# A change to a kernel

A Trainium2 kernel in Tile. Each change is traced through the code before it is run; then its result is given, and at the end why.

## The reference

~~~python
import numpy as np
import jax
import jax.numpy as jnp
def _softmax(x, axis=-1):
    return jax.nn.softmax(x, axis=axis)
def _gelu(x):
    return jax.nn.gelu(x, approximate=True)
def _silu(x):
    return jax.nn.silu(x)
def _sigmoid(x):
    return jax.nn.sigmoid(x)
def _layernorm(x, axis=-1, eps=1e-5):
    m = jnp.mean(x, axis=axis, keepdims=True)
    v = jnp.var(x, axis=axis, keepdims=True)
    return (x - m) / jnp.sqrt(v + eps)
def _scatter_add(tgt, idx, src, axis=0):
    return tgt.at[idx].add(src)
def _segment_sum(src, seg, n):
    return jax.ops.segment_sum(src, seg, n)
kernel_name = 'mk_conv_preact_d2_conv_nchw256_f5fdcb'
def setup_inputs(seed: int = 0):
    np.random.seed(seed)
    _w = jnp.asarray
    def _rec_inputs():
        import jax
        import jax.numpy as jnp
        _gk = jax.random.key(seed)
        x = -0.0002023 + 1 * jax.random.normal(jax.random.fold_in(_gk, 1), (8, 256, 56, 56), jnp.float32)
        return x
    x = _rec_inputs()
    def _L0_conv_setup():
        import jax, jax.numpy as jnp
        import numpy as np
        K = 7
        PAD = 3
        G = 16
        key = jax.random.key(seed)
        ks = jax.random.split(key, 5)
        B, C, H, W = (8, 256, 56, 56)
        Cr = C // 4
        return {'x': jax.random.normal(ks[0], (B, C, H, W), dtype=jnp.float32), 'w_reduce': jax.random.normal(ks[1], (Cr, C), dtype=jnp.float32) * 0.05, 'b_reduce': jax.random.normal(ks[2], (Cr,), dtype=jnp.float32) * 0.05, 'w_span': jax.random.normal(ks[3], (K * K * G, Cr), dtype=jnp.float32) * 0.05, 'b_span': jax.random.normal(ks[4], (K * K * G,), dtype=jnp.float32) * 0.05}
    _L0_conv_all = _L0_conv_setup()
    _L0_conv_in = {k: v for k, v in _L0_conv_all.items() if k in ('w_reduce', 'b_reduce', 'w_span', 'b_span', )}
    del _L0_conv_all
    def _L1_conv_setup():
        import jax, jax.numpy as jnp
        import numpy as np
        from jax import lax
        BN_EPS = 1e-05
        def ternary_quantize(x):
            mx, mn = (jnp.max(x), jnp.min(x))
            lo = mn + (mx - mn) / 3
            hi = mx - (mx - mn) / 3
            return jnp.where(x < lo, -1.0, jnp.where(x > hi, 1.0, 0.0)).astype(x.dtype)
        def noised_tri_conv(x, w):
            tw = w - jnp.mean(w)
            tq = ternary_quantize(tw)
            out = lax.conv_general_dilated(x, tq, window_strides=(1, 1), padding=((1, 1), (1, 1)), dimension_numbers=('NCHW', 'OIHW', 'NCHW'))
            center = tq[:, :, 1, 1]
            extra = lax.stop_gradient(jnp.einsum('bchw,oc->bohw', x, center))
            return out + extra
        def batch_norm_train(x, gamma, beta):
            mean = jnp.mean(x, axis=(0, 2, 3), keepdims=True)
            var = jnp.var(x, axis=(0, 2, 3), keepdims=True)
            xhat = (x - mean) * lax.rsqrt(var + BN_EPS)
            return xhat * gamma[None, :, None, None] + beta[None, :, None, None]
        key = jax.random.key(seed)
        k = jax.random.split(key, 7)
        C = 256
        x = jax.random.normal(k[0], (16, C, 56, 56), dtype=jnp.float32)
        w1 = jax.random.normal(k[1], (C, C, 3, 3), dtype=jnp.float32) * 0.05
        w2 = jax.random.normal(k[2], (C, C, 3, 3), dtype=jnp.float32) * 0.05
        g1 = jax.random.uniform(k[3], (C,), dtype=jnp.float32, minval=0.5, maxval=1.5)
        b1 = jax.random.normal(k[4], (C,), dtype=jnp.float32) * 0.1
        g2 = jax.random.uniform(k[5], (C,), dtype=jnp.float32, minval=0.5, maxval=1.5)
        b2 = jax.random.normal(k[6], (C,), dtype=jnp.float32) * 0.1
        return {'x': x, 'w1': w1, 'w2': w2, 'g1': g1, 'b1': b1, 'g2': g2, 'b2': b2}
    _L1_conv_all = _L1_conv_setup()
    _L1_conv_in = {k: v for k, v in _L1_conv_all.items() if k in ('w1', 'w2', 'g1', 'b1', 'g2', 'b2', )}
    del _L1_conv_all
    return {
        "x": x,
        "L0_conv_w_reduce": _L0_conv_in["w_reduce"],
        "L0_conv_b_reduce": _L0_conv_in["b_reduce"],
        "L0_conv_w_span": _L0_conv_in["w_span"],
        "L0_conv_b_span": _L0_conv_in["b_span"],
        "L1_conv_w1": _L1_conv_in["w1"],
        "L1_conv_w2": _L1_conv_in["w2"],
        "L1_conv_g1": _L1_conv_in["g1"],
        "L1_conv_b1": _L1_conv_in["b1"],
        "L1_conv_g2": _L1_conv_in["g2"],
        "L1_conv_b2": _L1_conv_in["b2"],
    }
def reference(x, L0_conv_w_reduce, L0_conv_b_reduce, L0_conv_w_span, L0_conv_b_span, L1_conv_w1, L1_conv_w2, L1_conv_g1, L1_conv_b1, L1_conv_g2, L1_conv_b2):
    import jax
    import jax.numpy as jnp
    def _L0_conv_ref(x, w_reduce, b_reduce, w_span, b_span):
        import jax, jax.numpy as jnp
        import numpy as np
        K = 7
        PAD = 3
        G = 16
        B, C, H, W = x.shape
        ker = jnp.einsum('bchw,oc->bohw', x, w_reduce) + b_reduce[None, :, None, None]
        ker = jnp.einsum('bchw,oc->bohw', ker, w_span) + b_span[None, :, None, None]
        ker = ker.reshape(B, G, 1, K * K, H, W)
        xp = jnp.pad(x, ((0, 0), (0, 0), (PAD, PAD), (PAD, PAD)))
        patches = jnp.stack([xp[:, :, i:i + H, j:j + W] for i in range(K) for j in range(K)], axis=2)
        patches = patches.reshape(B, G, C // G, K * K, H, W)
        out = (ker * patches).sum(axis=3)
        return out.reshape(B, C, H, W)
    def _L1_conv_ref(x, w1, w2, g1, b1, g2, b2):
        import jax, jax.numpy as jnp
        import numpy as np
        from jax import lax
        BN_EPS = 1e-05
        def ternary_quantize(x):
            mx, mn = (jnp.max(x), jnp.min(x))
            lo = mn + (mx - mn) / 3
            hi = mx - (mx - mn) / 3
            return jnp.where(x < lo, -1.0, jnp.where(x > hi, 1.0, 0.0)).astype(x.dtype)
        def noised_tri_conv(x, w):
            tw = w - jnp.mean(w)
            tq = ternary_quantize(tw)
            out = lax.conv_general_dilated(x, tq, window_strides=(1, 1), padding=((1, 1), (1, 1)), dimension_numbers=('NCHW', 'OIHW', 'NCHW'))
            center = tq[:, :, 1, 1]
            extra = lax.stop_gradient(jnp.einsum('bchw,oc->bohw', x, center))
            return out + extra
        def batch_norm_train(x, gamma, beta):
            mean = jnp.mean(x, axis=(0, 2, 3), keepdims=True)
            var = jnp.var(x, axis=(0, 2, 3), keepdims=True)
            xhat = (x - mean) * lax.rsqrt(var + BN_EPS)
            return xhat * gamma[None, :, None, None] + beta[None, :, None, None]
        out1 = noised_tri_conv(x, w1)
        out1 = batch_norm_train(out1, g1, b1)
        out1 = jax.nn.relu(out1)
        out2 = noised_tri_conv(out1, w2)
        out2 = batch_norm_train(out2, g2, b2)
        return jax.nn.relu(out1 + out2)
    def _gn(v, G=32, eps=1e-5):
        B_, C_, H_, W_ = v.shape
        g = v.reshape(B_, G, C_ // G, H_, W_)
        m = jnp.mean(g, axis=(2, 3, 4), keepdims=True)
        s = jnp.var(g, axis=(2, 3, 4), keepdims=True)
        return ((g - m) / jnp.sqrt(s + eps)).reshape(v.shape)
    def _ln_c(v, eps=1e-6):
        m = jnp.mean(v, axis=1, keepdims=True)
        s = jnp.var(v, axis=1, keepdims=True)
        return (v - m) / jnp.sqrt(s + eps)
    def _ln_t(v, eps=1e-5):
        m = jnp.mean(v, axis=-1, keepdims=True)
        s = jnp.var(v, axis=-1, keepdims=True)
        return (v - m) / jnp.sqrt(s + eps)
    def _to_tokens(v):
        B_, C_, H_, W_ = v.shape
        return v.reshape(B_, C_, H_ * W_).transpose(0, 2, 1)
    def _from_tokens(t, like):
        B_, C_, H_, W_ = like.shape
        return t.transpose(0, 2, 1).reshape(B_, C_, H_, W_)
    x = x + _L0_conv_ref(_gn(x), L0_conv_w_reduce, L0_conv_b_reduce, L0_conv_w_span, L0_conv_b_span)
    x = x + _L1_conv_ref(_gn(x), L1_conv_w1, L1_conv_w2, L1_conv_g1, L1_conv_b1, L1_conv_g2, L1_conv_b2)
    return x
~~~

## The kernel

This version passes the check below. Parts that the changes do not touch are left out, as marked.

~~~python
# ... lines 1 to 5 stand in the diff
from concourse._compat import with_exitstack
F32 = mybir.dt.float32
F32R = mybir.dt.float32r
AF = mybir.ActivationFunctionType
ALU = mybir.AluOpType
AX = mybir.AxisListType
PSUM = bass.MemoryType.PSUM
DRAM = bass.MemoryType.DRAM
SBUF = bass.MemoryType.SB
P = 128
B, C, H, W = 8, 256, 56, 56
HW = H * W
CT = C // P
K, PAD, G = 7, 3, 16
KK = K * K
CR = C // 4
GN_EPS = 1e-5
BN_EPS = 1e-5
CH = P // 2
NCQ = C // CH
GQ = G // NCQ
GP = GQ // 2
HH = H // 2
NHW = HH * W
PY, PX = 3, 8
TY, TX = 10, W // PX
NP = PY * PX
NT = 2 * (TY - 1) * TX
NE = 2 * TX
QY, QX = PY + K - 1, PX + K - 1
NQ = QY * QX
LEAD = (PY - 1) * QX + PX - 1
WL = LEAD + NQ
NK = 4
NX = TX - NK
HQ = TY * PY + K - 1
RP = NK * P
SR = HH // 4
# ... lines 44 to 49 stand in the diff
NCB = 4
NC = NHW // NCB
WT = 6
HT = H // 4 // 2
HR = 4 * HT
NH = HR * W
NM = HT * W
RAW = HR + 1
WP = W + 2
# ... lines 59 to 66 stand in the diff
    ctx: ExitStack, tc: tile.TileContext,
    x, x_around, w_red, b_red, w_line, b_tile, w1, w2, g1, b1, g2, b2, grp, ident, half, side, out,
):
    nc = tc.nc
    out = out.rearrange("b c h w -> b c (h w)")
    const = ctx.enter_context(tc.tile_pool(name="const", bufs=1))
    small = ctx.enter_context(tc.tile_pool(name="small", bufs=2))
    dram = ctx.enter_context(tc.tile_pool(name="dram", bufs=1, space=DRAM))
    def scratch(name):
        return [[dram.tile([P, HW], F32, tag=f"{name}_{b}_{t}", name=f"{name}_{b}_{t}")
                 for t in range(CT)] for b in range(B)]
    x1_d, y1_d, y2_d = scratch("x1d"), scratch("y1d"), scratch("y2d")
    wq_d = [dram.tile([P, QS * CT * 3 * C], F32, tag=f"wqd{i}", name=f"wqd{i}") for i in range(2)]
    xt_d = [[dram.tile([HQ * QX, RP], F32, tag=f"xtd{i}_{c}", name=f"xtd{i}_{c}")
# ... lines 81 to 83 left out
    def loaded(shape, name, src):
        t_ = const_tile(shape, name)
        nc.scalar.dma_start(t_, src)
        return t_
    grp_sb = loaded([P, P], "grp_sb", grp)
    g1_sb, b1_sb, g2_sb, b2_sb = (
        loaded([P, CT], name + "_sb", src)
        for name, src in (("g1", g1), ("b1", b1), ("g2", g2), ("b2", b2)))
    st1, st2 = (const_tile([P, CT, 2, 2 * B + 2], name) for name in ("st1", "st2"))
    nc1, nc2 = (const_tile([P, CT], name) for name in ("nc1", "nc2"))
    mv2 = const_tile([P, B, NCQ, 2], "mv2")
    gn2h = const_tile([P, B, NCQ, 2], "gn2h")
    gn2 = const_tile([P, B, CT, 2], "gn2")
    def rstd_of(var, eps, name):
        n = var.shape[1]
        ve = small.tile([P, n], F32, tag=f"rs_ve{n}", name=f"ve_{name}")
        nc.vector.tensor_scalar(ve, var, eps, None, ALU.add)
# ... lines 101 to 105 left out
        nc.vector.tensor_tensor(e, r0, ve, ALU.mult)
        nc.vector.tensor_tensor(e, e, r0, ALU.mult)
        nc.vector.tensor_scalar(e, e, -0.5, 1.5, ALU.mult, ALU.add)
        r = small.tile([P, n], F32, tag=f"rs_r{n}", name=f"r_{name}")
        nc.vector.tensor_tensor(r, r0, e, ALU.mult)
# ... lines 111 to 113 left out
    def group_norm_params(mv, dst, psum_tile, name):
        n = mv.shape[1]
        ps = psum_tile(f"gnp_{name}")
        nc.tensor.matmul(ps[:, :2 * n], grp_sb, mv.rearrange("p n s -> p (n s)"),
                         start=True, stop=True)
        yield
# ... lines 120 to 122 left out
        nc.vector.tensor_tensor(d, mv[:, :, 0], gm[:, :, 0], ALU.subtract)
        nc.vector.tensor_tensor(d, d, d, ALU.mult)
        yield
        ps2 = psum_tile(f"gnp2_{name}")
        nc.tensor.matmul(ps2[:, :n], grp_sb, d, start=True, stop=True)
        yield
        var = small.tile([P, n], F32, tag=f"gn_var{n}", name=f"var_{name}")
        nc.vector.tensor_tensor(var, ps2[:, :n], gm[:, :, 1], ALU.add)
        rs = rstd_of(var, GN_EPS, name)
        nc.vector.tensor_copy(dst[:, :, 0], rs)
        nc.vector.scalar_tensor_tensor(dst[:, :, 1], gm[:, :, 0], -1.0, rs, ALU.mult, ALU.mult)
    def batch_norm_params(stats, shift, gamma, beta, name):
        mv = small.tile([P, CT, 2], F32, tag="bn_mv", name=f"bmv_{name}")
        nc.vector.tensor_reduce(mv, stats, AX.X, ALU.add)
        nc.vector.tensor_scalar(mv, mv, 1.0 / (B * HW), None, ALU.mult)
        d = small.tile([P, CT], F32, tag="bn_d", name=f"bd_{name}")
        nc.vector.tensor_tensor(d, mv[:, :, 0], mv[:, :, 0], ALU.mult)
        nc.vector.tensor_tensor(mv[:, :, 1], mv[:, :, 1], d, ALU.subtract)
        nc.vector.tensor_tensor(mv[:, :, 0], mv[:, :, 0], shift, ALU.subtract)
        rs = rstd_of(mv[:, :, 1], BN_EPS * SCALE * SCALE, name)
        sc = const_tile([P, CT], f"sc_{name}")
        nc.vector.tensor_tensor(sc, rs, gamma, ALU.mult)
        bi = const_tile([P, CT], f"bi_{name}")
# ... lines 146 to 183 stand in the diff
        yield
        ps = psum_tile(f"all_{name}")
        nc.tensor.transpose(ps[:, :2], v[:2, P:2 * P], transposer[:2, :2])
        ex = col(2)
        nc.vector.tensor_copy(ex, ps[:, :2])
# ... lines 189 to 242 stand in the diff
        return w
    def load(i, n, src_d):
        b, h = n // 2, n % 2
        raws = []
        for t in range(CT):
            raw = rawp.tile([P, RAW * W], F32, tag=f"raw{t}", name=f"raw{i}_{n}_{t}")
# ... lines 249 to 252 left out
    def conv_phase(i, begun, src_d, norm, stats, shift, dst_d, follow):
        wq, raws = begun
        def temp(name, tag, bufs):
            return tmpp.tile([P, CT, HT * WP], F32, tag=tag, bufs=bufs, name=name)
        def transform(n, raws, out):
# ... lines 258 to 260 left out
            for f in (2, 0, 1, 3):
# ... lines 262 to 264 left out
                for t in range(CT):
# ... lines 266 to 270 left out
            def lin(dst, x, c, y):
                nc.vector.scalar_tensor_tensor(dst, x, c, y, ALU.mult, ALU.add)
            def keep(k, r):
                hi, lo = (planes.tile([P, CT, HT * WP], F32R, tag=f"pl{j}",
                                      name=f"pl{i}_{n}_{k}_{j}") for j in range(2))
                nc.scalar.copy(hi, r)
                nc.vector.tensor_tensor(lo, r, hi.bitcast(F32), ALU.subtract)
                out[k] = [v.rearrange("p t (r w) -> p t r w", w=WP) for v in (hi, lo)]
            def tmp(name):
                return temp(f"{name}{i}_{n}", "ta", 4)
            def res(k):
                return temp(f"r{k}{i}_{n}", "tr", 4)
# ... lines 283 to 285 left out
            yield
# ... lines 287 to 301 left out
            nc.vector.scalar_tensor_tensor(r, u, 0.5, v, ALU.mult, ALU.subtract)
            keep(4, r)
            yield
# ... lines 305 to 309 left out
            yield
# ... lines 311 to 315 left out
            yield
        def statistics(n, y):
            if n == 0:
                mv = small.tile([P, CT, 2], F32, tag="sh_mv", name=f"sh_mv{i}")
                for to in range(CT):
                    st = small.tile([P, 6], F32, tag=f"sh_st{to}", name=f"sh_st{i}_{to}")
                    nc.vector.bn_stats(st, y[:, to, :NM])
                    nc.vector.bn_aggr(mv[:, to, :], st)
                nc.vector.tensor_scalar(shift, mv[:, :, 0], -1.0, None, ALU.mult)
            yield from sums(n, [y[:, to] for to in range(CT)])
        def sums(n, ys):
            for to, v in enumerate(ys):
                for j, f in enumerate((AF.Identity, AF.Square)):
                    dummy = wk.tile([P, NH], F32, tag="dummy", name=f"dummy{i}_{n}_{to}_{j}")
                    if len(v.shape) > 2:
                        dst = dummy[:, :v.shape[1] * v.shape[2]].rearrange(
                            "p (r w) -> p r w", w=v.shape[2])
                    else:
                        dst = dummy
                    nc.scalar.activation(dst, v, f, bias=shift[:, to:to + 1],
                                         accum_out=stats[:, to, j, n:n + 1])
                    yield
        def last_rows(n, y, k0, m):
            for _ in sums(n, [y[:, to].rearrange("p (r k) -> p r k", k=4 * W)
                              [:, :, k0 * W:(k0 + m) * W] for to in range(CT)]):
                pass
        done = iter(())
        nxt, begun = {}, ({}, None)
# ... lines 344 to 349 stand in the diff
            more = n + 1 < 2 * B
            steps = transform(n + 1, raws, nxt) if more else iter(())
            next(steps, None)
            final = n == 2 * B - 1
            if n + 2 < 2 * B:
                raws = load(i, n + 2, src_d)
            elif not final and follow:
                begun = {}, load(i + 1, 0, dst_d)
            y = wk.tile([P, CT, NH], F32, tag="y", bufs=2, name=f"y{i}_{n}")
            yr = [y.rearrange("p o (r k w) -> p o k r w", k=4, w=W)[:, :, k] for k in range(4)]
            def row_of(k, x, c, z, op):
                for to in range(CT):
                    nc.vector.scalar_tensor_tensor(yr[k][:, to], x[:, to], c, z[:, to],
                                                   ALU.mult, op)
            def half(name):
                return wk.tile([P, CT, HT, W], F32, tag=name, name=f"{name}{i}_{n}")
            m = {}
            for k in ORDER:
                ps = ps_c.tile([P, CT, 512], F32, tag="conv", name=f"c{i}_{n}_{k}")
                for to in range(CT):
                    c, last = 0, CT * 3 * 2 - 1
                    for part in cur[k]:
                        for t in range(CT):
                            for dx in range(3):
                                nc.tensor.matmul(
                                    ps[:, to, :NM], wq[k][:, t, dx, to * P:(to + 1) * P],
                                    part[:, t, :, dx:dx + W], start=(c == 0), stop=(c == last))
                                c += 1
                if final and follow:
                    begun[0][k] = weights(i + 1, k)
                m[k] = ps[:, :, :NM].rearrange("p o (r w) -> p o r w", w=W)
                next(done, None)
# ... lines 382 to 384 left out
                if k == 2:
                    s, d = half("s"), half("d")
                    nc.vector.tensor_tensor(s, m[1], e, ALU.add)
                    nc.vector.tensor_tensor(d, m[1], e, ALU.subtract)
                elif k == 4:
                    s2, d2 = half("s2"), half("d2")
                    nc.vector.tensor_tensor(s2, m[3], e, ALU.add)
                    nc.vector.tensor_tensor(d2, m[3], e, ALU.subtract)
                    nc.vector.tensor_tensor(yr[1], d2, d, ALU.subtract)
                    row_of(2, s2, 2.0, s, ALU.subtract)
                    for z, z2, c in ((s, s2, 0.5), (d, d2, 4.0)):
                        flat, flat2 = (v.rearrange("p o r w -> p (o r w)") for v in (z, z2))
                        nc.vector.scalar_tensor_tensor(flat, flat2, c, flat,
                                                       ALU.mult, ALU.subtract)
                    if final:
                        last_rows(n, y, 1, 2)
                elif k == 0:
                    row_of(0, m[0], 1.5, s, ALU.add)
                    if final:
                        last_rows(n + 1, y, 0, 1)
                elif k == 5:
                    row_of(3, m[5], 6.0, d, ALU.add)
                    if final:
                        last_rows(n + 2, y, 3, 1)
                next(steps, None)
# ... lines 410 to 416 stand in the diff
        ps_p = ph1.enter_context(tc.tile_pool(name="ps_p", bufs=2, space=PSUM))
        ps_a = ph1.enter_context(tc.tile_pool(name="ps_a", bufs=2, space=PSUM))
        def ps_tile(name):
            return ps_p.tile([P, 2, 512], F32, tag="ps", name=name)
        def ps_one(name):
            return ps_a.tile([P, 512], F32, tag="pt", name=name)
        def ps_flat(name):
            return ps_tile(name).rearrange("p a f -> p (a f)")
        apool = ph1.enter_context(tc.tile_pool(name="apool", bufs=1))
        early = ph1.enter_context(tc.tile_pool(name="early", bufs=1))
# ... lines 427 to 432 stand in the diff
            part = slice(j * NHW // 2, (j + 1) * NHW // 2)
            nc.sync.dma_start(xs[b, c][:, part], x[b, c, :, part])
        def gn1_stats(b, c, j):
            if j == 0:
                gst1[c] = small.tile([P, NCB, 6], F32, tag="gn_st", name=f"st_{b}_{c}")
# ... lines 438 to 442 left out
        def params(b):
            dst = small.tile([P, NCQ, 2], F32, tag="gn1", name=f"gn1_{b}")
            yield from group_norm_params(mvs.pop(b), dst, ps_one, f"a{b}")
            for c in range(NCQ):
                nc.vector.tensor_scalar(
                    wrn[:, c, :].rearrange("p (i r) -> p i r", i=2),
                    wr[:, c, :].unsqueeze(1).to_broadcast([P, 2, CR]),
                    dst[:, c, 0:1], None, ALU.mult)
            edge = small.tile([P, 2, NCQ], F32, tag="gn1e", name=f"gn1e_{b}")
            for j in range(2):
                nc.vector.tensor_scalar(edge[:, j], dst[:, :, 1], side_sb[:, j:j + 1], None, ALU.mult)
            prm[b], prm_edge[b] = dst, edge
            yield
            ps = ps_one(f"br_{b}")
            for c in range(NCQ):
                for i in range(2):
                    nc.tensor.matmul(ps[i * CR:(i + 1) * CR, :1], wr[:CH, c, :], dst[:CH, c, 1:2],
                                     start=(c == 0), stop=(c == NCQ - 1))
            yield
            nc.vector.tensor_tensor(brn, br, ps[:, :1], ALU.add)
        def gn2_params(b0, b1):
            yield from group_norm_params(
                mv2[:, b0:b1].rearrange("p b t s -> p (b t) s"),
                gn2h[:, b0:b1].rearrange("p b t s -> p (b t) s"), ps_one, f"gn2_{b0}")
            for h in range(2):
                rows = slice(h * CH, (h + 1) * CH)
# ... lines 469 to 474 left out
        def fixed(shape, name, src=None, pool=fix):
            t_ = pool.tile(shape, F32, tag=name, name=name)
            if src is not None:
                nc.scalar.dma_start(t_, src)
            return t_
        kr = [fixed([P, PX, NT + (NE if py == 0 else 0)], f"kr{py}", pool=early)
              for py in range(PY)]
        wl = fixed([P, NCQ, GP, WL], "wl", pool=early)
        bt = fixed([NQ, NCQ, GQ, NP], "bt", pool=early)
        xn = fixed([P, NK, SR, QX], "xn")
        wr, wrn = fixed([P, NCQ, CR], "wr"), fixed([P, NCQ, 2 * CR], "wrn")
        ident_sb = fixed([P, P], "ident_sb", ident)
# ... lines 487 to 490 left out
            nc.scalar.dma_start(wr[j * CH:(j + 1) * CH], w_red.rearrange("(t p) o -> p t o", p=CH))
        nc.scalar.dma_start(wl, w_line)
        nc.scalar.dma_start(bt, b_tile)
        side_sb = fixed([P, 2], "side_sb", side)
        nc.gpsimd.memset(xn, 0.0)
# ... lines 496 to 501 stand in the diff
                e = n * QX * RP // P
                nc.sync.dma_start(
                    bass.AP(d[:].tensor, d[:].offset + r0 * QX * RP, [[e, P], [1, e]]), zero[:, :e])
        def reduce(b, py):
            n = len(range(py, HH, PY))
            for i0 in range(0, n, TY // 2):
                m = min(TY // 2, n - i0)
                ps = ps_tile(f"pk_{b}_{py}_{i0}")
                r0 = i0 * PY + py
                for c in range(NCQ):
                    for h in range(2):
                        rows = slice(h * CH, (h + 1) * CH)
                        src = xs[b, c].rearrange("p (r w) -> p r w", w=W)
                        nc.tensor.matmul(ps[:, h, :m * W], wrn[rows, c, :],
                                         src[rows, r0:r0 + (m - 1) * PY + 1:PY, :],
                                         start=(c == 0), stop=(c == NCQ - 1))
                src = ps[:, :, :m * W].rearrange("p h (k x) -> p h x k", x=PX)
                whole = min(m, TY - 1 - i0)
                nc.scalar.activation(
                    kr[py][:, :, :NT].rearrange("p x (h k) -> p h x k", h=2)
                    [:, :, :, i0 * TX:(i0 + whole) * TX],
                    src[:, :, :, :whole * TX], AF.Identity, bias=brn)
                if whole < m:
                    nc.scalar.activation(
                        kr[py][:, :, NT:].rearrange("p x (h k) -> p h x k", h=2),
                        src[:, :, :, whole * TX:], AF.Identity, bias=brn)
        PLACES = ((PAD, 0, PX, 0), (0, PX - PAD, PAD, -1), (PAD + PX, 0, PAD, 1))
        def spread(dst, src, k0, nk, scale, bias):
            v = src.rearrange("p (r k j) -> p k r j", k=TX, j=PX)
            for x0, j0, n, d in PLACES:
                i, f = max(k0 + d, 0), min(k0 + d + nk, TX)
                nc.gpsimd.tensor_scalar(
                    dst[:, i - d - k0:f - d - k0, :, x0:x0 + n], v[:, i:f, :, j0:j0 + n],
                    scale, bias, ALU.mult, ALU.add)
        def surround(b, c):
            dst, p = xe[c % 2], prm[b]
            around = work.tile([P, 2, PAD * W], F32, tag="xa", bufs=1, name=f"xa_{b}_{c}")
            nc.sync.dma_start(around.rearrange("p s f -> p (s f)"), x_around[b, c])
            for part in (0, 1, None, 2, 3):
                if part is None:
                    for j, r0 in enumerate((0, PAD + HH)):
                        spread(dst[:, :, r0:r0 + PAD], around[:, j], NK, NX,
                               p[:, c, 0:1], prm_edge[b][:, j, c:c + 1])
                else:
                    r0 = part * SR
# ... lines 547 to 549 left out
        def prep(b):
            for c in range(NCQ):
                d = xt_d[b % 2][c][:]
                def store(src, row, o=None, d=d):
                    n = src.shape[0]
                    if o is None:
                        src, to = src.rearrange("p k c -> p (k c)"), [[1, RP]]
                    else:
                        to = [[P, NK], [1, CH]]
                    nc.sync.dma_start(
                        bass.AP(d.tensor, d.offset + row * QX * RP + (o or 0), [[RP, n]] + to), src)
# ... lines 561 to 576 left out
        tasks = []
# ... lines 578 to 581 left out
        def load_q(b, c, ty):
            q = qpool.tile([P, TX, P], F32, tag="q", name=f"q_{b}_{c}_{ty}")
            d = xt_d[b % 2][c][:]
            src = bass.AP(d.tensor, d.offset + PY * ty * QX * RP, [[RP, NQ], [1, RP]])
# ... lines 586 to 599 left out
        def generate(b, c, a):
            whole, rest = (v.rearrange("q t (g p) -> q g p t", g=GQ) for v in views(a))
            for u in range(NU):
# ... lines 603 to 605 left out
                nv, g0 = n - na, 2 * gp
                order = list(range(nv, n)) + list(range(nv))
                for j in order:
                    py, px = (p0 + j) // PX, (p0 + j) % PX
                    o = LEAD - py * QX - px
                    for i in range(2):
                        rows = slice(i * CR, (i + 1) * CR)
                        if j < nv:
                            dst = ps[:NQ, i, j:nv * nt:nv]
                        else:
                            dst = ps[:NQ, i, j * nt:(j + 1) * nt]
# ... lines 617 to 651 left out
        def pick_out(b, c, ty, ps, n):
# ... lines 653 to 657 left out
            nc.vector.scalar_tensor_tensor(iv, odd, half_sb[:, 1:2], iv, ALU.mult, ALU.add)
            y, m = ty * PY, n // PX
            xv = xs[b, c][:, y * W:(y + m) * W].rearrange("p (y t x) -> p y t x", t=TX, x=PX)
            nc.gpsimd.tensor_tensor(
                xv, xv, iv.rearrange("p t (y x) -> p y t x", x=PX), ALU.add)
        queue = [(b, c, ty) for b in range(B) for c in range(NCQ) for ty in range(TY)]
# ... lines 664 to 668 left out
        def store_x1(b, c, h):
            nc.sync.dma_start(
                x1_d[b][c // 2][c % 2 * CH:(c % 2 + 1) * CH, h * NHW:(h + 1) * NHW],
                xs[b, c][h * CH:(h + 1) * CH])
        gst = {}
        def gn2_stats(b, c, ty):
            if ty == 1:
                gst[b, c] = (small.tile([P, NCB, 6], F32, tag="gn_st2", name=f"st2_{b}_{c}"), 0)
            st, j = gst[b, c]
            while j < NCB and ((j + 1) * NC <= ty * PY * W or ty == TY):
# ... lines 679 to 681 left out
            if ty == TY:
                nc.vector.bn_aggr(mv2[:, b, c, :], st.rearrange("p n s -> p (n s)"))
        newest = {}
        def pin(start=False):
            here = nc.cur_bb.bb.instructions
            fresh = []
            for i in reversed(here):
                if newest.get("all") is i:
# ... lines 690 to 697 left out
                                             mybir.DependencyReason.DATA),
                        reason="order of the text")
                newest[i.engine] = i
        for c in range(NCQ):
            for j in range(NCB):
# ... lines 703 to 710 stand in the diff
        for _ in params(0):
# ... lines 712 to 732 stand in the diff
        PARAMS_AT, STRIPS_AT = 20, 23
        QUANT_AT = 8
        rows = [(b, c, ty) for b, c in quarters for ty in range(TY)]
        for k in rows[:QLEAD]:
# ... lines 737 to 743 stand in the diff
            a = a_next
            gen = iter(())
            if m + 1 < len(quarters):
                a_next = matrices(m + 1)
                gen = generate(*quarters[m + 1], a_next)
                around = surround(*quarters[m + 1])
            more = b + 1 < B
            for ty in range(TY):
                r = c * TY + ty
                if last is not None and ty in (2, 3):
                    store_x1(*last, ty - 2)
# ... lines 755 to 757 left out
                row = apply_row(b, c, a, ty)
# ... lines 759 to 763 left out
                if ty % 2:
                    next(strips, None)
                if ty % 2 == 0:
                    for k in rows[m * TY + ty + QLEAD:m * TY + ty + QLEAD + 2]:
                        transpose_q(*k)
                next(norm, None)
                if ty == 1 and last is not None:
                    gn2_stats(*last, TY)
                elif ty >= 2:
                    gn2_stats(b, c, ty - 1)
                if more and 4 <= r < 20:
# ... lines 775 to 786 stand in the diff
            last = b, c
        for _ in quant:
            pass
        transfer(len(tasks))
        gn2_stats(*last, TY)
        for h in range(2):
            store_x1(*last, h)
# ... lines 794 to 803 stand in the diff
            if engine is nc.scalar:
# ... lines 805 to 812 stand in the diff
        sc1, bi1 = batch_norm_params(st1, nc1, g1_sb, b1_sb, "bn1")
        def norm_y1(dst, src, b, t, engine):
            bias, scale = bi1[:, t:t + 1], sc1[:, t:t + 1]
            if engine is nc.scalar:
                nc.scalar.activation(dst, src, AF.Relu, bias=bias, scale=scale)
            else:
                nc.vector.tensor_scalar(dst, src, scale, bias, ALU.mult, ALU.add)
                nc.vector.tensor_scalar(dst, dst, 0.0, None, ALU.max)
# ... lines 821 to 843 stand in the diff
    import concourse.bacc as bacc
    from concourse.bass_utils import run_bass_kernel_spmd
    def per_channel(v):
        return np.ascontiguousarray(np.asarray(v).reshape(CT, P).T)
# ... lines 848 to 854 stand in the diff
    xh = np.asarray(x)
    around = np.zeros((B, C, 2, 2, PAD, W), np.float32)
    around[:, :, 0, 1], around[:, :, 1, 0] = xh[:, :, HH:HH + PAD], xh[:, :, HH - PAD:HH]
    ws = np.asarray(L0_conv_w_span).reshape(NCQ, GP, 2, K, K, CR).transpose(2, 5, 0, 1, 3, 4)
    w_line = np.zeros((2, CR, NCQ, GP, WL), np.float32)
    bs = np.asarray(L0_conv_b_span).reshape(NCQ, GQ, K, K)
    b_tile = np.zeros((QY, QX, NCQ, GQ, PY, PX), np.float32)
    for ky in range(K):
        o = LEAD + ky * QX
        w_line[..., o:o + K] = ws[..., ky, :]
        for kx in range(K):
            for py in range(PY):
                for px in range(PX):
                    b_tile[py + ky, px + kx, :, :, py, px] = bs[:, :, ky, kx]
    even = np.arange(P) // 16 % 2 == 0
    ins = {
        "x": by_quarter(xh.reshape(B, C, 2, NHW)),
        "x_around": by_quarter(around),
        "w_red": np.ascontiguousarray(np.asarray(L0_conv_w_reduce).T),
        "b_red": np.ascontiguousarray(np.asarray(L0_conv_b_reduce).reshape(CR, 1)),
        "w_line": w_line.reshape(P, NCQ, GP, WL),
        "b_tile": b_tile.reshape(NQ, NCQ, GQ, NP),
        "w1": conv_weight(L1_conv_w1),
        "w2": conv_weight(L1_conv_w2),
        "g1": per_channel(L1_conv_g1),
        "b1": per_channel(L1_conv_b1),
        "g2": per_channel(L1_conv_g2),
# ... lines 882 to 894 left out
    args.append(nc.dram_tensor("out_y", (B, C, H, W), F32, kind="ExternalOutput").ap())
# ... lines 896 to 899 left out
~~~

## The check

Each version is built for the chip and then run in the instruction-level simulator with its race detector on. The run must end, and the outputs must be finite and agree with the reference within bounds. A version can fail by a data race, a semaphore race, a deadlock, NaN or inf, wrong values, a read of memory that it has not written, or a refusal by the build. The simulator fills memory that was never written with NaN and refuses most reads of bytes that still belong to an earlier tile. Tile gives a tile its slot at its first write; tiles of one tag take their slots in the order in which the code first writes them, while other ready work may be reordered; a deadlock over slots is found when the kernel is built. The race detector takes semaphore waits and drains, with what follows from them, as order. Queue order serves between TensorE's matmuls and transposes, except in the row-tile case below; on another engine it does not order a compute instruction's write after an earlier compute instruction's read, whatever the distance. It also counts as data races, when nothing orders them, two engines on one PSUM bank and 32-partition quadrant, reads included; two matmuls from different row tiles of one tiling mode into one bank and quadrant; and two Pool instructions in which different Q7 cores both read or both write the same 16 partitions, the cores being counted from each operand's start partition. A wait on an engine's compute instruction covers its earlier compute instructions. Most reads of SBUF or PSUM bytes last written under another tensor's name are refused, padding included.

## Change 1, to the kernel above

~~~diff
--- before.py
+++ after.py
@@ -1,5 +1,5 @@
 from contextlib import ExitStack
-from itertools import chain
+from itertools import chain, islice
 import concourse.bass as bass
 import concourse.tile as tile
 from concourse import mybir, bass_isa
@@ -44,6 +44,7 @@
 NSP = SR * QX
 UNITS = ((0, 3, 0), (3, 3, 0), (6, 2, 0), (8, 4, 2), (12, 4, 1), (16, 4, 2), (20, 4, 1))
 NU = GP * len(UNITS)
+A_COLS = (NT * NP + NE * PX) * GQ
 PER_ROW = (2, 1, 2, 1, 2, 1, 2, 1, 2, 0)
 NQB = 4
 QLEAD = 2
@@ -59,8 +60,8 @@
 SCALE = 6.0
 ORDER = (1, 2, 3, 4, 0, 5)
 QN, QJ = 96, 3 * C // 96
-QS = 3 + WT - 2
-SLOT = (0, 3, 4, 5, 6, 2)
+QS = WT
+SLOT = (0, 2, 3, 4, 5, 1)
 QM = 6
 @with_exitstack
 def involution_tri_block_kernel(
@@ -146,38 +147,34 @@
         nc.vector.tensor_tensor(bi, mv[:, :, 0], sc, ALU.mult)
         nc.vector.tensor_tensor(bi, beta, bi, ALU.subtract)
         return sc, bi
-    def quantize(dst, w_dram, pool, transposer, psum_tile, tasks, name):
+    def piece_of(pool, name):
+        return pool.tile([P, (4 + QS) * QN], F32, tag="piece", name=f"piece_{name}")
+    def extremes(w, cols, pool, transposer, psum_tile, name):
         nf = CT * 9 * C
-        def piece():
-            return pool.tile([P, (3 + QS) * QN], F32, tag="piece", name=f"piece_{name}")
-        cols = pool.tile([P, 32], F32, tag="cols", name=f"cols_{name}")
-        n_cols = [0]
+        n_cols = [3]
         def col(n=1):
             n_cols[0] += n
             return cols[:, n_cols[0] - n:n_cols[0]]
         s, mx, mn = col(QM), col(QM), col(QM)
         f = nf // QM
         for j in range(QM):
-            v = piece()
-            nc.sync.dma_start(v[:, :f], w_dram[:, j * f:(j + 1) * f])
-            yield
-            nc.vector.tensor_reduce(mx[:, j:j + 1], v[:, :f], AX.X, ALU.max)
-            nc.vector.tensor_reduce(mn[:, j:j + 1], v[:, :f], AX.X, ALU.min)
-            nc.scalar.activation(v[:, :f], v[:, :f], AF.Identity, accum_out=s[:, j:j + 1])
-            yield
+            v = w[:, j * f:(j + 1) * f]
+            nc.vector.tensor_reduce(mx[:, j:j + 1], v, AX.X, ALU.max)
+            nc.vector.tensor_reduce(mn[:, j:j + 1], v, AX.X, ALU.min)
+            nc.scalar.activation(v, v, AF.Identity, accum_out=s[:, j:j + 1])
             yield
         sums, ends = col(), col(2)
         nc.vector.tensor_reduce(sums, s, AX.X, ALU.add)
         nc.vector.tensor_reduce(ends[:, 0:1], mx, AX.X, ALU.max)
         nc.vector.tensor_reduce(ends[:, 1:2], mn, AX.X, ALU.min)
         nc.vector.tensor_scalar(ends[:, 1:2], ends[:, 1:2], -1.0, None, ALU.mult)
-        v = piece()
+        v = piece_of(pool, name)
         nc.vector.memset(v[:, :P], 1.0)
         yield
         ps = psum_tile(f"ends_{name}")
         nc.tensor.matmul(ps[:, P:P + 1], v[:, :P], sums, start=True, stop=True)
         nc.tensor.transpose(ps[:2, :P], ends, transposer)
-        mean, top = col(), col()
+        mean, top = cols[:, 0:1], col()
         nc.vector.tensor_scalar(mean, ps[:, P:P + 1], 1.0 / (P * nf), None, ALU.mult)
         nc.vector.tensor_reduce(top[:2], ps[:2, :P], AX.X, ALU.max)
         nc.vector.tensor_copy(v[:2, P:2 * P], top[:2].to_broadcast([2, P]))
@@ -189,54 +186,56 @@
         amx, amn = ex[:, 0:1], ex[:, 1:2]
         nc.vector.tensor_tensor(amx, amx, mean, ALU.subtract)
         nc.vector.tensor_scalar(amn, amn, -1.0, mean, ALU.mult, ALU.subtract)
-        yield
         d, q0, r, th = (col() for _ in range(4))
         nc.vector.tensor_tensor(d, amx, amn, ALU.subtract)
         nc.vector.tensor_scalar(q0, d, 1.0 / 3.0, None, ALU.mult)
         nc.vector.scalar_tensor_tensor(r, q0, -2.0, d, ALU.mult, ALU.add)
         nc.vector.tensor_tensor(r, r, q0, ALU.subtract)
+        nc.vector.scalar_tensor_tensor(th, r, 1.0 / 3.0, q0, ALU.mult, ALU.add)
+        nc.vector.tensor_tensor(cols[:, 1:2], amn, th, ALU.add)
+        nc.vector.tensor_tensor(cols[:, 2:3], amx, th, ALU.subtract)
         yield
-        nc.vector.scalar_tensor_tensor(th, r, 1.0 / 3.0, q0, ALU.mult, ALU.add)
-        nc.vector.tensor_tensor(amn, amn, th, ALU.add)
-        nc.vector.tensor_tensor(amx, amx, th, ALU.subtract)
-        lo, hi = amn, amx
-        yield
+    def quantize(dst, w_dram, cols, pool, tasks, name):
+        mean, lo, hi = (cols[:, k:k + 1] for k in range(3))
         for t in range(CT):
             for j in range(QJ):
-                v = piece()
+                v = piece_of(pool, name)
                 w, u = v[:, :3 * QN], v[:, 3 * QN:]
                 o = (t * QJ + j) * 3 * QN
                 nc.sync.dma_start(w, w_dram[:, o:o + 3 * QN])
                 yield
+                yield
                 g = u[:, :3 * QN]
                 nc.vector.tensor_scalar(g, w, mean, hi, ALU.subtract, ALU.is_gt)
                 nc.vector.tensor_scalar(w, w, mean, lo, ALU.subtract, ALU.is_lt)
+                yield
                 nc.vector.tensor_tensor(g, g, w, ALU.subtract)
-                yield
                 def part(x, k):
                     return x[:, k * QN:(k + 1) * QN]
                 c0, c1 = max(C, j * QN) - j * QN, min(2 * C, (j + 1) * QN) - j * QN
                 if c0 < c1:
-                    g1 = part(u, 1)[:, c0:c1]
+                    g1 = part(u, 0)[:, c0:c1]
                     nc.vector.tensor_scalar(g1, g1, 2.0, None, ALU.mult)
                 e, f = part(w, 0), part(w, 1)
-                g0, g1, g2 = (part(u, k) for k in range(3))
+                g1, g0, g2 = (part(u, k) for k in range(3))
                 nc.vector.tensor_tensor(e, g0, g2, ALU.add)
+                yield
                 nc.vector.scalar_tensor_tensor(f, g2, 4.0, g0, ALU.mult, ALU.add)
-                yield
                 nc.vector.tensor_tensor(part(u, 3), e, g1, ALU.add)
                 nc.vector.tensor_tensor(part(u, 4), e, g1, ALU.subtract)
+                yield
                 nc.vector.scalar_tensor_tensor(part(u, 5), g1, 2.0, f, ALU.mult, ALU.add)
                 nc.vector.scalar_tensor_tensor(part(u, 6), g1, -2.0, f, ALU.mult, ALU.add)
-                def store(u=u, o=t * 3 * C + j * QN):
+                def store(u=u[:, QN:], o=t * 3 * C + j * QN):
                     nc.sync.dma_start(
                         bass.AP(dst[:].tensor, dst[:].offset + o,
                                 [[QS * CT * 3 * C, P], [CT * 3 * C, QS], [1, QN]]), u)
                 tasks.append(store)
-                for _ in range(3):
-                    yield
+                yield
+                yield
     def weights(i, k):
-        w = wqp.tile([P, CT, 3, C], F32R, tag=f"wq{k}", name=f"wq{i}_{k}")
+        w = (wqb if k in ORDER[4:] else wqa).tile([P, CT, 3, C], F32R, tag=f"wq{k}",
+                                                  name=f"wq{i}_{k}")
         n = CT * 3 * C
         nc.sync.dma_start(w.rearrange("p t k o -> p (t k o)").bitcast(F32),
                           wq_d[i - 1][:, SLOT[k] * n:(SLOT[k] + 1) * n])
@@ -344,6 +343,9 @@
         for _ in transform(0, raws, nxt):
             pass
         raws = load(i, 1, src_d)
+        for k in ORDER:
+            if k not in wq:
+                wq[k] = weights(i, k)
         for n in range(2 * B):
             b, h = n // 2, n % 2
             cur, nxt = nxt, {}
@@ -410,7 +412,8 @@
             for _ in steps:
                 pass
             for to in range(CT):
-                nc.sync.dma_start(dst_d[b][to][:, h * NH:(h + 1) * NH], y[:, to])
+                (nc.scalar if final else nc.sync).dma_start(
+                    dst_d[b][to][:, h * NH:(h + 1) * NH], y[:, to])
             done = statistics(n, y)
         return begun
     with ExitStack() as ph1:
@@ -427,6 +430,7 @@
         fix = ph1.enter_context(tc.tile_pool(name="fix", bufs=1))
         xpool = ph1.enter_context(tc.tile_pool(name="xpool", bufs=2 * NCQ - 1, side="right"))
         work = ph1.enter_context(tc.tile_pool(name="work", bufs=2))
+        apool1 = ph1.enter_context(tc.tile_pool(name="apool1", bufs=1))
         def load_x(b, c, j):
             if j == 0:
                 xs[b, c] = xpool.tile([P, NHW], F32, tag="x", name=f"x_{b}_{c}")
@@ -496,6 +500,12 @@
         xe = [fixed([P, NX, HQ, QX], f"xe{i}") for i in range(2)]
         for v in xe:
             nc.gpsimd.memset(v, 0.0)
+        nf = CT * 9 * C
+        wf = apool1.tile([P, A_COLS], F32, tag="a1", name="wf")
+        for i, v in enumerate((w1, w2)):
+            for j in range(2):
+                o = j * nf // 2
+                nc.sync.dma_start(wf[:, i * nf + o:i * nf + o + nf // 2], v[:, o:o + nf // 2])
         zero = xn.rearrange("p k r x -> p (k r x)")
         for d in (d for ds in xt_d for d in ds):
             for r0, n in ((0, PAD), (PAD + HH, HQ - PAD - HH)):
@@ -703,8 +713,7 @@
                 gn1_stats(0, c, j)
         def matrices(m):
             return (apool if m % 2 == 0 else apool1).tile(
-                [P, (NT * NP + NE * PX) * GQ], F32, tag=f"a{m % 2}", name=f"a_{m}")
-        apool1 = ph1.enter_context(tc.tile_pool(name="apool1", bufs=1))
+                [P, A_COLS], F32, tag=f"a{m % 2}", name=f"a_{m}")
         qpool = ph1.enter_context(tc.tile_pool(name="qpool", bufs=NQB))
         pieces = ph1.enter_context(tc.tile_pool(name="pieces", bufs=1))
         pin(start=True)
@@ -712,21 +721,30 @@
             pass
         strips, around = prep(0), surround(0, 0)
         a_next = matrices(0)
+        thresholds = [pieces.tile([P, 32], F32, tag=f"cols{i}", name=f"cols{i}") for i in range(2)]
+        ext = [extremes(wf[:, i * nf:(i + 1) * nf], thresholds[i], pieces, ident_sb, ps_one, f"w{i}")
+               for i in range(2)]
+        found = chain(*(islice(v, QM) for v in ext), *ext)
         for py in range(PY):
             next(strips)
             transfer(len(tasks))
             reduce(0, py)
+            for _ in range(3):
+                next(found)
         for u, _ in enumerate(generate(0, 0, a_next)):
             if u < 4 or u % 3 == 0 and u < 12:
                 next(strips)
                 transfer(len(tasks))
             elif u < 9:
                 next(around)
+            next(found, None)
             pin()
             if u == 5:
                 for _ in range(NQB):
                     prefetch()
         for _ in around:
+            pass
+        for _ in found:
             pass
         quarters = [(b, c) for b in range(B) for c in range(NCQ)]
         X_AT = (0, 1, 4, 5, 7, 8, 14, 15)
@@ -737,7 +755,7 @@
             transpose_q(*k)
         pin()
         norm = iter(())
-        quant = chain(*(quantize(wq_d[i], v, pieces, ident_sb, ps_one, tasks, f"w{i + 1}")
+        quant = chain(*(quantize(wq_d[i], v, thresholds[i], pieces, tasks, f"w{i + 1}")
                         for i, v in enumerate((w1, w2))))
         last = None
         for m, (b, c) in enumerate(quarters):
@@ -775,12 +793,12 @@
                     gn1_stats(b + 1, (r - 4) // NCB, (r - 4) % NCB)
                 pick_out(b, c, ty, *row)
                 next(norm, None)
-                if m * TY + ty >= QUANT_AT:
-                    next(quant, None)
                 for _ in range(PER_ROW[ty]):
                     next(gen, None)
                 if ty % 2 == 0 and m + 1 < len(quarters):
                     next(around)
+                if m * TY + ty >= QUANT_AT:
+                    next(quant, None)
                 pin()
             for _ in gen:
                 pass
@@ -794,10 +812,11 @@
         for _ in gn2_params(B - 1, B):
             pass
     with ExitStack() as ph2:
-        rawp, wqp, pad, tmpp, planes, wk, ps_c = (
+        rawp, wqa, wqb, pad, tmpp, planes, wk, ps_c = (
             ph2.enter_context(tc.tile_pool(name=name, bufs=bufs, space=space))
             for name, bufs, space in (
-                ("rawp", 1, SBUF), ("wqp", 1, SBUF), ("pad", 1, SBUF), ("tmpp", 1, SBUF),
+                ("rawp", 1, SBUF), ("wqa", 1, SBUF), ("wqb", 1, SBUF), ("pad", 1, SBUF),
+                ("tmpp", 1, SBUF),
                 ("planes", 8, SBUF), ("wk", 1, SBUF), ("ps_c", 4, PSUM)))
         def norm_x1(dst, src, b, t, engine):
             bias, scale = gn2[:, b, t, 1:2], gn2[:, b, t, 0:1]
@@ -805,8 +824,9 @@
                 nc.scalar.activation(dst, src, AF.Identity, bias=bias, scale=scale)
             else:
                 nc.vector.tensor_scalar(dst, src, scale, bias, ALU.mult, ALU.add)
+        rawp.tile([P, 16], F32, tag="space", name="space")
         begun = load(1, 0, x1_d)
-        begun = {k: weights(1, k) for k in ORDER}, begun
+        begun = {k: weights(1, k) for k in ORDER[:3]}, begun
         xp = pad.tile([P, 4, CT, HT + 1, WP], F32, tag="xp", name="xp")
         nc.gpsimd.memset(xp, 0.0)
         begun = conv_phase(1, begun, x1_d, norm_x1, st1, nc1, y1_d, True)
@@ -821,23 +841,26 @@
         conv_phase(2, begun, y1_d, norm_y1, st2, nc2, y2_d, False)
     sc2, bi2 = batch_norm_params(st2, nc2, g2_sb, b2_sb, "bn2")
     with ExitStack() as ph4:
-        fa, fb, fc = (ph4.enter_context(tc.tile_pool(name=name, bufs=1))
-                      for name in ("fa", "fb", "fc"))
-        homes = {"y1": (fc, fa), "y2": (fc, fb), "x1": (fc, fb, fb)}
-        def loaded_image(name, j, src):
+        fa, fb, fc, fd = (ph4.enter_context(tc.tile_pool(name=name, bufs=1))
+                          for name in ("fa", "fb", "fc", "fd"))
+        homes = {"y1": (fd, fa), "y2": (fd, fb), "x1": (fd, fb, fc)}
+        def home(name, j):
             k = j % len(homes[name])
-            v = homes[name][k].tile([P, HW], F32, tag=f"{name}{k}", name=f"{name}f_{j}")
-            nc.sync.dma_start(v, src)
-            return v
-        for b in range(B):
-            for t in range(CT):
-                y1, y2, x1 = (loaded_image(name, b * CT + t, src[b][t])
-                              for name, src in (("y1", y1_d), ("y2", y2_d), ("x1", x1_d)))
+            return homes[name][k].tile([P, HW], F32, tag=f"{name}{k}", name=f"{name}f_{j}")
+        for j in range(B * CT):
+            b, t = j // CT, j % CT
+            y1f, y2f, x1f = (home(name, j) for name in ("y1", "y2", "x1"))
+            n = {B * CT - 2: 2, B * CT - 1: 4}.get(j, 1)
+            f = HW // n
+            for cols in (slice(k * f, (k + 1) * f) for k in range(n)):
+                y1, y2, x1 = y1f[:, cols], y2f[:, cols], x1f[:, cols]
+                for v, src in ((y1, y1_d), (y2, y2_d), (x1, x1_d)):
+                    nc.sync.dma_start(v, src[b][t][:, cols])
                 nc.scalar.activation(y1, y1, AF.Relu, bias=bi1[:, t:t + 1], scale=sc1[:, t:t + 1])
                 nc.vector.scalar_tensor_tensor(y1, y2, sc2[:, t:t + 1], y1, ALU.mult, ALU.add)
                 nc.scalar.activation(y1, y1, AF.Relu, bias=bi2[:, t:t + 1])
                 nc.vector.tensor_tensor(x1, x1, y1, ALU.add)
-                nc.scalar.dma_start(out[b, t * P:(t + 1) * P, :], x1)
+                nc.scalar.dma_start(out[b, t * P:(t + 1) * P, cols], x1)
 def kernel(x, L0_conv_w_reduce, L0_conv_b_reduce, L0_conv_w_span, L0_conv_b_span,
            L1_conv_w1, L1_conv_w2, L1_conv_g1, L1_conv_b1, L1_conv_g2, L1_conv_b2):
     import numpy as np
@@ -848,7 +871,7 @@
     def conv_weight(w):
         v = np.asarray(w).reshape(C, CT, P, 3, 3).transpose(2, 1, 3, 4, 0)
         return np.ascontiguousarray(
-            v.reshape(P, CT, 3, QJ, QN).transpose(0, 1, 3, 2, 4).reshape(P, -1))
+            v.reshape(P, CT, 3, QJ, QN)[:, :, [1, 0, 2]].transpose(0, 1, 3, 2, 4).reshape(P, -1))
     def by_quarter(v):
         return np.ascontiguousarray(v.reshape(B, NCQ, CH, 2, -1).transpose(0, 1, 3, 2, 4)
                                     .reshape(B, NCQ, P, -1))
~~~

### Trace

1. Hunks in order.
   - `islice` is imported.
   - `A_COLS` names the old matrix width.
   - `QS` goes from 7 to 6, and `SLOT` becomes (0,2,3,4,5,1).
   - `quantize` splits into `extremes` (thresholds from resident `wf`) and `quantize`. `cols` now comes from outside, and the piece layout is reordered.
   - `weights` picks pool `wqa` or `wqb`.
   - `conv_phase` loads missing weights after `load(i, 1, ...)`, and its last y store moves to `nc.scalar`.
   - `apool1` opens earlier, and `wf` takes tag `a1`.
   - `thresholds` (tags `cols0`, `cols1`) and the chain `found` are added. The `quant` step moves to the end of the row.
   - ph2 gains `wqa`, `wqb` and a `space` tile, and only three weights load up front.
   - ph4 is re-homed and its last two images are cut into columns.
   - The host weight order becomes ky = 1, 0, 2.

2. Weight layout. The host array before the permutation is (P, CT, ky, QJ, QN), and `[:, :, [1, 0, 2]]` acts on ky. One piece of 288 columns therefore holds g1, g0, g2.
   - The device unpacks `g1, g0, g2 = (part(u, k) for k in range(3))`, which matches.
   - The centre doubling uses `part(u, 0)[:, c0:c1]`, which is ky = 1. With QN=96, j=2 covers columns 192 to 287, so c0=64 and c1=96. j=5 covers 480 to 575, so c0=0 and c1=32. Together with j=3 and j=4 this covers exactly 256 to 511, which is kx=1.

3. Does the store still place each plane where `weights` reads it? The piece has (4+6)*96 = 960 columns, the old size. `u` has seven parts, and `u[:, QN:]` drops g1 and keeps six: g0, g2, then parts 3 to 6.
   - `SLOT` reads k=0 from 0, k=5 from 1 and k=1..4 from 2..5.
   - Parts 3..6 are e+g1, e-g1, f+2g1 and f-2g1, in the old order.
   - The destination AP has QS=6 planes of step 1536, and `wq_d` is 6*1536 wide. The largest read ends at (5+1)*1536, in bounds.

4. Column budget of `cols`, 32 wide. It starts at 3; s, mx and mn take 18, giving 21. `sums` gives 22, `ends` 24, `top` 25, `ex` 27, and the four of d, q0, r, th give 31. It fits.
   - Columns 0, 1 and 2 are written by `tensor_scalar(mean, ...)` and by the two final `tensor_tensor` lines, before the generator ends.
   - `for _ in found: pass` exhausts both generators before `quant` is built, so `mean`, `lo` and `hi` are written under the same tile before any read. The arithmetic of lo and hi is the old one.

5. The chain `found`. Each `extremes` yields six times in the loop, and f = 4608/6 = 768. `islice(v, QM)` takes exactly six items and does not touch a seventh, so the loops of both generators run first, twelve steps. The three `py` trips take nine by `next(found)`, so no StopIteration arises. The other steps run inside `generate` with a default.
   - Piece slots: ext0 first writes its piece by `memset` and last reads it in the second transpose. ext1's piece comes after ext0 is exhausted by `*ext`. One slot suffices.
   - The ones in `v[:, :P]` feed the matmul, and `v[:2, P:2 * P]` is written before its transpose.

6. `wf` in tag `a1`. The width is (126*24 + 14*8)*4 = 12544 columns, and two weights take 9216. The DMA halves of 2304 columns cover all 9216 before the reads.
   - `a_1` has the same tag and one slot. Could its first write be queued before a later read of `wf` and so block for ever? `matrices(1)` is called at m=0, after `for _ in found: pass`. All readers of `wf` stand earlier in the text, so the slot can be released.
   - The in-place ScalarE Identity over `v` follows two VectorE reads of the same slice. Tile tracks that write after read across engines.

7. The single `piece` slot in `quantize` is the delicate place. Per piece the yields are 2 after the load, then 1, 1, 1, and 2 after the store is queued: seven. There are 2*2*8 = 32 pieces, so 224 steps against 320-8 = 312 rows; quant finishes in time.
   - The store is a deferred task. It is appended at step s, and the next piece's DMA is issued at s+2, formerly s+3. Two row bodies lie between only partly: step s is at the end of row r, row r+1 runs whole, and row r+2 runs up to its own quant step.
   - Both rows' transfers precede the next piece.
   - Is the store always out by then? The body of `transfer` and the per-row call sit in left-out lines, so the drain rate cannot be checked. If a store were late, the pinned text order would block the new piece for ever. The printed lines do not show that. The old spacing was three steps with the call placed earlier in the row, so the margin shrinks by at most one row's transfer.

8. PSUM for `extremes`: tag `pt` has two slots. Each tile is allocated and fully read between two yields, so no tile is held while another user allocates. The matmul and transpose into one bank accumulate nothing and write disjoint columns, 128 and 0 to 127; TensorE order covers them.

9. ph2 weights. `ORDER[4:]` is (0,5), so `wqb` gets wq0 and wq5, and `wqa` gets wq1 to wq4. In phase 1 the dict holds 1, 2, 3; the new loop adds 4, 0, 5 before the first matmul. In phase 2 the dict is filled in the last trip for all six k, so the loop adds none.
   - Each `weights(2, k)` is issued after the last `wq[k]` matmul of its k, as its one slot requires.
   - The `space` tile is never written or read, so no unwritten byte is used. It adds 64 bytes per partition. Printed ph2 tiles: rawp 13056, weights 36864, pad 14848, temps 25984, planes 51968 and wk about 47000, near 190000, below about 212992 with const and small still to add.

10. The final store through `nc.scalar` is a plain HWDGE copy, legal there. The later load of the y1 rows is tied to it by Tile's DRAM tile tracking and a completion semaphore, not by queue order, which the Trainium skill's DMA page says would not order it.

11. ph4. Seven image tags of 12544 bytes make 87808, as before. For j=14, n=2 and f=1568; for j=15, n=4 and f=784; all of 3136 is covered. Each slice is loaded, computed and stored on the same `cols`, with b=j//2 and t=j%2. x1 has slots j%3, one tag each, matching before.

12. ph1 space. `wf` shares `a1`, and a second 128-byte column tile is the growth. The total cannot be formed, since the `work` tiles are left out.

13. Weighing. Layout, slots, thresholds and new reads all close. The riskiest new access is the DMA of the next piece over a deferred store, closed only as far as the two trailing `yield` lines. Next is `a_1` over `wf`, closed by `for _ in found: pass`. The forecast is a pass, with a slot deadlock as the main residual risk.

Verdict before the run: it passes the check (chance of passing: 82 in 100).

### Result

The version passed the check. It also gave the right result on a Trainium2 chip.

## Why change 1 passed

A near version gave wrong values:

~~~text
output 0 (8, 256, 56, 56): relative error 4.137e-01 (under 2e-2 is asked for); farthest at (2, 124, 52, 39): -2.0701382160186768 for 8.094714164733887
~~~

From that version to this one (the hunks that bear on the fault; 6 others are left out):

~~~diff
--- before.py
+++ after.py
@@ -862,5 +872,5 @@
         v = np.asarray(w).reshape(C, CT, P, 3, 3).transpose(2, 1, 3, 4, 0)
         return np.ascontiguousarray(
-            v.reshape(P, CT, 3, QJ, QN).transpose(0, 1, 3, 2, 4).reshape(P, -1))
+            v.reshape(P, CT, 3, QJ, QN)[:, :, [1, 0, 2]].transpose(0, 1, 3, 2, 4).reshape(P, -1))
     def by_quarter(v):
         return np.ascontiguousarray(v.reshape(B, NCQ, CH, 2, -1).transpose(0, 1, 3, 2, 4)
~~~

The likeliest place for this change to break is the agreement between the host's weight order and the names that `quantize` gives to its parts. The device now unpacks `g1, g0, g2 = (part(u, k) for k in range(3))` and doubles the centre tap in `part(u, 0)`, so the first 96 columns of each 288-column group must hold ky = 1. The host line `v.reshape(P, CT, 3, QJ, QN)[:, :, [1, 0, 2]]` puts them there.

The near version differs from this one in seven hunks, and the only one shown as bearing on the fault is the host line, not the device code that reads part 0 as g1. It therefore had the new device order with the old host order 0, 1, 2. It took ky = 0 as the centre row, doubled the wrong tap, and built e+g1, e-g1 and f±2g1 with two kernel rows exchanged. Maximum, minimum and sum over the weights do not depend on order, so the thresholds stayed right and the values finite. That fits the message: relative error 4.137e-01 with finite numbers. The message names no line. The other six hunks are not printed and are marked as not bearing on the fault; adding the host line alone is not run.

The rule comes from the code: host packing and device unpacking must use one order.

The trace in hindsight. The forecast was right. Step 2 decided it: it paired the host's ky order with `g1, g0, g2` and the doubled columns 64 to 95, all of 288 to 479, and 0 to 31. Step 3's six planes, step 4's 31 columns, step 6's 12544 and 9216, and step 7's 224 of 312 steps recount as stated. Step 7 rested on the left-out body of `transfer`, and step 12 on the left-out `work` tiles; the pass settles both doubts for the build, the store being out before the next piece and the space sufficing.

To carry over. When a change reorders the parts that a device routine unpacks from a host-packed array, trace one group of columns from the host permutation to each named part and to any tap scaled on its own. Statistics over the whole array will not show a mismatch.
